# A change to a kernel

A Trainium2 kernel in Tile. Each change is traced through the code before it is run; then its result is given, and at the end why.

## The inputs

From the reference program:

~~~python
kernel_name = 'mk_prb_d1_jaxref_r8_6bbae1'
~~~

The reference program's inputs, by name, type and shape:

~~~text
L0_attn_x: float32 [32, 256, 128]
L0_attn_Wq: float32 [128, 128]
L0_attn_Wk: float32 [128, 128]
L0_attn_Wv: float32 [128, 128]
L0_attn_Wo: float32 [128, 128]
L0_ffn_ln1_w: float32 [128]
L0_ffn_ln1_b: float32 [128]
L0_ffn_in_proj_w: float32 [384, 128]
L0_ffn_in_proj_b: float32 [384]
L0_ffn_out_proj_w: float32 [128, 128]
L0_ffn_out_proj_b: float32 [128]
L0_ffn_ln2_w: float32 [128]
L0_ffn_ln2_b: float32 [128]
L0_ffn_router_w: float32 [8, 128]
L0_ffn_w1: float32 [8, 128, 256]
L0_ffn_w2: float32 [8, 256, 128]
~~~

## The kernel

This version passes the check below.

~~~python
import math
from contextlib import ExitStack
import numpy as np
import concourse.bass as bass
import concourse.tile as tile
from concourse import mybir
from concourse._compat import with_exitstack
from concourse.ap import dram_disjoint_views
F32 = mybir.dt.float32
BF16 = mybir.dt.bfloat16
I32 = mybir.dt.int32
AF = mybir.ActivationFunctionType
ALU = mybir.AluOpType
AX = mybir.AxisListType
PSUM = bass.MemoryType.PSUM
P = 128
NB = 32
SEQ = 256
NH, HD = 16, 8
NE, FF = 8, 256
NCHUNK = 16
NTILE = 64
BLK = 256
NBLK = 2 * NTILE * P // BLK + NE - 1
EPS = 1e-5
NEG = -1.0e30
C_ID = 0
C_PAD = C_ID + P
C_VAR = C_PAD + 2 * P
C_ONE9 = C_VAR + P
C_HALF = C_ONE9 + 1
C_M4 = C_HALF + 2
C_CAUSAL = C_M4 + 4
C_IOTA = C_CAUSAL + 32
C_TRI = C_IOTA + NE
C_ONES = C_TRI + P
C_BLK = C_ONES + P
C_BEFORE = C_BLK + NBLK
C_ALL = C_BEFORE + NE * NE
def constants():
    c = np.zeros((P, C_ALL), np.float32)
    c[:, C_ID:C_ID + P] = np.eye(P)
    for n in range(NH):
        g, m = n // 2 % 2, n // 4 * 2 + n % 2
        for d in range(HD):
            c[8 * n:8 * n + 8, C_PAD + g * P + 16 * m + d] -= 1.0 / HD
            c[8 * n + d, C_PAD + g * P + 16 * m + d] += 1.0
    for m in range(8):
        c[16 * m:16 * m + 8, C_VAR + 16 * m + 8] = 1.0 / (HD - 1)
        c[16 * m + 9, C_ONE9] = 1.0
    p = np.arange(P)
    c[p, C_HALF + (p // 16) % 2] = 1.0
    c[p, C_M4 + (p // 8) % 4] = 1.0
    c[:, C_CAUSAL:C_CAUSAL + 32] = np.where(np.arange(32)[None, :] <= (p % 32)[:, None], 0.0, NEG)
    c[:, C_IOTA:C_IOTA + NE] = np.arange(NE) - NE
    c[:, C_TRI:C_TRI + P] = p[:, None] < p[None, :]
    c[:, C_ONES:C_ONES + P] = 1.0
    c[:, C_BLK:C_BLK + NBLK] = BLK * np.arange(NBLK)
    e = np.arange(NE)
    c[:, C_BEFORE:C_BEFORE + NE * NE] = (e[None, :] < e[:, None]).reshape(1, -1)
    return c
@with_exitstack
def block_kernel(
    ctx: ExitStack,
    tc: tile.TileContext,
    x: bass.AP,
    Wq: bass.AP,
    Wk: bass.AP,
    Wv: bass.AP,
    Wo: bass.AP,
    ln1_w: bass.AP,
    ln1_b: bass.AP,
    in_proj_w: bass.AP,
    in_proj_b: bass.AP,
    out_proj_w: bass.AP,
    out_proj_b: bass.AP,
    ln2_w: bass.AP,
    ln2_b: bass.AP,
    router_w: bass.AP,
    w1: bass.AP,
    w2: bass.AP,
    consts: bass.AP,
    out: bass.AP,
):
    nc = tc.nc
    ctx.enter_context(nc.allow_non_contiguous_dma(reason="vectors over partitions"))
    xv = x.rearrange("s (i c k) e -> i c s (k e)", c=4, k=4)
    cp = ctx.enter_context(tc.tile_pool(name="cp", bufs=1))
    cst = cp.tile([P, C_ALL], F32, name="cst")
    nc.sync.dma_start(cst, consts)
    ident = cst[:, C_ID:C_ID + P]
    cpad = cst[:, C_PAD:C_PAD + 2 * P]
    cvar = cst[:, C_VAR:C_VAR + P]
    one9 = cst[:, C_ONE9:C_ONE9 + 1]
    half = cst[:, C_HALF:C_HALF + 2]
    iota = cst[:, C_IOTA:C_IOTA + NE]
    xnT = cp.tile([P, NCHUNK, 512], F32, name="xnT")
    zx = cp.tile([P, NTILE, P], F32, name="zx")
    lg = cp.tile([P, NTILE, NE], F32, name="lg")
    dp = ctx.enter_context(tc.tile_pool(name="dp", bufs=1, space=bass.MemoryType.DRAM))
    resd = dp.tile([NB, SEQ, P], F32, name="resd")
    xsd = dp.tile([NBLK * BLK, P], F32, name="xsd")
    ysd = dp.tile([NBLK * BLK, P], F32, name="ysd")
    vald = dp.tile([NCHUNK, P, 4, 16 * (HD + 1)], F32, name="vald")
    posd = dp.tile([NB, SEQ, 2], I32, name="posd")
    gated = dp.tile([NB, SEQ, 2], F32, name="gated")
    xsd_views = dram_disjoint_views(xsd, 2 * NTILE)
    rv = resd.rearrange("s (i c k) e -> i c s (k e)", c=4, k=4)
    vec = cp.tile([P, 7], F32, name="vec")
    for n, v in enumerate((ln1_w, ln1_b, ln2_w, ln2_b)):
        nc.gpsimd.dma_start(vec[:, n:n + 1], v.rearrange("(p o) -> p o", o=1))
    nc.gpsimd.dma_start(vec[:, 4:7], in_proj_b.rearrange("(t p) -> p t", p=P))
    l1w, l1b, l2w, l2b = (vec[:, n:n + 1] for n in range(4))
    bq, bk, bv = (vec[:, n:n + 1] for n in range(4, 7))
    bout = cp.tile([P, P], F32, name="bout")
    nc.gpsimd.dma_start(bout, out_proj_b.partition_broadcast(P))
    identb = cp.tile([P, P], BF16, name="identb")
    nc.vector.tensor_copy(identb, ident)
    causalb = cp.tile([P, 32], BF16, name="causalb")
    nc.vector.tensor_copy(causalb, cst[:, C_CAUSAL:C_CAUSAL + 32])
    bk4 = cp.tile([P, 4], F32, name="bk4")
    nc.vector.tensor_scalar(bk4, cst[:, C_M4:C_M4 + 4], bk, None, ALU.mult)
    one9s = cp.tile([P, 2], F32, name="one9s")
    nc.vector.tensor_scalar(one9s, half, one9, None, ALU.mult)
    mhalf = cp.tile([P, 4, 1], F32, name="mhalf")
    nc.vector.memset(mhalf, -0.5)
    wv = cp.tile([P, P], F32, name="wv")
    wo = cp.tile([P, P], F32, name="wo")
    inT = cp.tile([P, 3, P], F32, name="inT")
    outT = cp.tile([P, P], F32, name="outT")
    rT = cp.tile([P, NE], F32, name="rT")
    wqk = cp.tile([P, 2, 2, P], F32, name="wqk")
    bh = ctx.enter_context(tc.tile_pool(name="bh", bufs=2))
    axs = ExitStack()
    ax = axs.enter_context(tc.tile_pool(name="ax", bufs=7))
    def load(i):
        xt = ax.tile([P, 4, P], F32, tag="xt", name=f"xt{i}")
        for c in range(4):
            nc.sync.dma_start(xt[32 * c:32 * c + 32].rearrange("s k e -> s (k e)"), xv[i, c])
        return xt
    AHEAD = 3
    xts = {i: load(i) for i in range(AHEAD)}
    with tc.tile_pool(name="ld", bufs=1) as ld, tc.tile_pool(name="pld", bufs=2, space=PSUM) as pld:
        ipw = ld.tile([P, 3, P], F32, name="ipw")
        nc.scalar.dma_start(ipw, in_proj_w.rearrange("(t p) e -> p t e", p=P))
        opw = ld.tile([P, P], F32, name="opw")
        nc.scalar.dma_start(opw, out_proj_w)
        rw = ld.tile([NE, P], F32, name="rw")
        nc.scalar.dma_start(rw, router_w)
        qkw = ld.tile([P, 2, P], F32, name="qkw")
        nc.scalar.dma_start(qkw[:, 0, :], Wq)
        nc.scalar.dma_start(qkw[:, 1, :], Wk)
        nc.scalar.dma_start(wv, Wv)
        nc.scalar.dma_start(wo, Wo)
        pt = pld.tile([P, 4, P], F32, tag="pt", name="pt0")
        for n in range(3):
            nc.tensor.transpose(pt[:, n, :], ipw[:, n, :], ident)
        nc.tensor.transpose(pt[:, 3, :], opw, ident)
        nc.vector.tensor_copy(inT[:, 0:2, :], pt[:, 0:2, :])
        nc.vector.tensor_copy(
            inT[:, 2, :].rearrange("p (j g d) -> p j g d", j=4, g=4),
            pt[:, 2, :].rearrange("p (g j d) -> p j g d", j=4, g=4),
        )
        nc.vector.tensor_copy(outT, pt[:, 3, :])
        bvs = ld.tile([P, P], F32, name="bvs")
        nc.vector.tensor_copy(bvs, bv.to_broadcast([P, P]))
        pbo = pld.tile([P, P], F32, tag="pt", name="pbo")
        nc.tensor.matmul(pbo, bvs, outT, start=True, stop=True)
        nc.vector.tensor_tensor(bout, bout, pbo, ALU.add)
        pt = pld.tile([P, 4, P], F32, tag="pt", name="pt1")
        nc.tensor.transpose(pt[:, 0, :], qkw[:, 0, :], ident)
        nc.tensor.transpose(pt[:, 1, :], qkw[:, 1, :], ident)
        nc.tensor.transpose(pt[:, 2, 0:NE], rw, ident[0:NE, 0:NE])
        qkT = ld.tile([P, 2, P], F32, name="qkT")
        nc.vector.tensor_copy(qkT, pt[:, 0:2, :])
        nc.vector.tensor_copy(rT, pt[:, 2, 0:NE])
        for n in range(2):
            pw = pld.tile([P, 2 * P], F32, tag="pt", name=f"pw{n}")
            nc.tensor.matmul(pw, qkT[:, n, :], cpad, start=True, stop=True)
            nc.vector.tensor_copy(wqk[:, n].rearrange("p g m -> p (g m)"), pw)
    pu = ctx.enter_context(tc.tile_pool(name="pu", bufs=4, space=PSUM))
    pw = ctx.enter_context(tc.tile_pool(name="pw", bufs=4, space=PSUM))
    def bank_u(shape, name):
        return pu.tile(shape, F32, tag="u", name=name)
    def bank_w(shape, name):
        return pw.tile(shape, F32, tag="w", name=name)
    NV = 3
    vaugs = []
    for n in range(NV):
        va = bh.tile([P, 2, NH, 32], F32, tag=f"va{n}", name=f"va{n}", bufs=1)
        nc.gpsimd.memset(va, 0.0)
        for h in range(2):
            nc.gpsimd.memset(va.rearrange("p i (m h) d -> p (i m) h d", h=2)[:, :, h, 16 + h:17 + h], 1.0)
        vaugs.append(va)
    mts = []
    for n in range(2):
        mt = bh.tile([P, 2, P], F32, tag=f"mt{n}", name=f"mt{n}", bufs=1)
        nc.gpsimd.memset(mt, 0.0)
        mts.append(mt)
    apools = ExitStack()
    a1 = apools.enter_context(tc.tile_pool(name="a1", bufs=1))
    a2 = apools.enter_context(tc.tile_pool(name="a2", bufs=2))
    vs, vbs = [], []
    for n in range(2):
        v = a1.tile([P, 4, 4, 4, HD + 1], F32, tag=f"v{n}", name=f"v{n}")
        nc.gpsimd.memset(v.rearrange("p j k g d -> p (j k g) d")[:, :, HD:HD + 1], 1.0)
        vs.append(v)
        vb = a1.tile([P, 4, 4, 16 * (HD + 1)], F32, tag=f"vb{n}", name=f"vb{n}")
        nc.gpsimd.memset(vb, 0.0)
        vbs.append(vb)
    NZ = 32
    zero = a1.tile([P, 1, NBLK * BLK // NZ], F32, tag="zero", name="zero")
    nc.gpsimd.memset(zero, 0.0)
    xsz = xsd.rearrange("(p r) w -> p (r w)", p=P).rearrange("p (n w) -> p n w", n=NZ)
    def clear(n):
        nc.sync.dma_start(xsz[:, 3 * n:min(3 * n + 3, NZ)], zero.to_broadcast([P, min(3, NZ - 3 * n), NBLK * BLK // NZ]))
    rss, nrm, mvs, zns, hTs, qTs, kbt, scs, prs, pTs, wps, os, oTs, x1s, h2s = ({} for _ in range(15))
    def stats(src, tag, i, bufs=2):
        st = a2.tile([P, 4, 6], F32, tag="st", name=f"st{tag}{i}")
        mv = a2.tile([P, 4, 2], F32, tag=f"mv{tag}", name=f"mv{tag}{i}")
        for k in range(4):
            nc.vector.bn_stats(st[:, k, :], src[:, k, :])
            nc.vector.bn_aggr(mv[:, k, :], st[:, k, :])
        rs = a2.tile([P, 4, 1], F32, tag=f"rs{tag}", name=f"rs{tag}{i}")
        nc.gpsimd.tensor_scalar(rs, mv[:, :, 1:2], EPS, None, ALU.add)
        nc.gpsimd.tensor_tensor(rs, rs, mhalf, ALU.pow)
        return mv, rs
    def measure(i):
        mv, rs = stats(xts[i], "a", i)
        nb = a2.tile([P, 4, 1], F32, tag="nb", name=f"nb{i}")
        nc.gpsimd.tensor_tensor(nb, mv[:, :, 0:1], rs, ALU.mult)
        nc.gpsimd.tensor_scalar(nb, nb, -1.0, None, ALU.mult)
        r2 = a2.tile([P, 4, 1], F32, tag="r2", name=f"r2{i}")
        nc.gpsimd.tensor_tensor(r2, rs, rs, ALU.mult)
        nc.gpsimd.tensor_tensor(r2, r2, mv[:, :, 1:2], ALU.mult)
        nc.gpsimd.tensor_scalar(r2, r2, EPS, None, ALU.add)
        nc.gpsimd.tensor_tensor(r2, r2, mhalf, ALU.pow)
        nrm[i] = rs, nb, r2
    def tokens(i):
        return zx[:, 4 * i:4 * i + 4]
    def norms(i):
        rs, nb, r2 = nrm.pop(i)
        for k in range(4):
            nc.scalar.activation(
                tokens(i)[:, k, :], xts[i][:, k, :], AF.Identity, bias=nb[:, k, :], scale=rs[:, k, :]
            )
        zns[i] = a2.tile([P, 4, P], F32, tag="zn", name=f"zn{i}")
        nc.gpsimd.tensor_tensor(zns[i], tokens(i), r2.to_broadcast([P, 4, P]), ALU.mult)
    def transposed(src, tag, i):
        pt = bank_u([P, 4, P], f"pt{tag}{i}")
        for k in range(4):
            nc.tensor.transpose(pt[:, k, :], src[:, k, :], ident)
        return pt.rearrange("p k t -> p (k t)")
    def turn_in(i):
        nc.scalar.copy(xnT[:, i, :], transposed(tokens(i), "a", i))
        hTs[i] = a2.tile([P, 512], F32, tag="hT", name=f"hT{i}")
        nc.scalar.activation(hTs[i], transposed(zns.pop(i), "b", i), AF.Identity, bias=l1b, scale=l1w)
        nc.gpsimd.tensor_tensor(tokens(i), tokens(i), bout.unsqueeze(1).to_broadcast([P, 4, P]), ALU.add)
    def project_in(i):
        hT = hTs.pop(i)
        pk = bank_u([P, 512], f"pk{i}")
        nc.tensor.matmul(pk, inT[:, 1, :], hT, start=True, stop=True)
        kb = kbt[i] = a2.tile([P, 4, 512], F32, tag="kb", name=f"kb{i}")
        for j in range(4):
            m = cst[:, C_M4 + j:C_M4 + j + 1]
            nc.scalar.activation(kb[:, j, :], pk, AF.Identity, bias=bk4[:, j:j + 1], scale=m)
        pq = bank_u([P, 512], f"pq{i}")
        nc.tensor.matmul(pq, inT[:, 0, :], hT, start=True, stop=True)
        qTs[i] = a2.tile([P, 512], F32, tag="qT", name=f"qT{i}")
        nc.scalar.activation(qTs[i], pq, AF.Identity, bias=bq, scale=1.0)
        pv = bank_u([P, 4, 4, 32], f"pv{i}")
        for k in range(4):
            nc.tensor.matmul(pv[:, :, k, :], hT[:, k * P:(k + 1) * P], inT[:, 2, :], start=True, stop=True)
        nc.scalar.copy(
            vs[i % 2].rearrange("p j k g d -> p (j k g) d")[:, :, 0:HD],
            pv.rearrange("p j k (g d) -> p (j k g) d", d=HD),
        )
        nc.sync.dma_start(vald[i], vs[i % 2].rearrange("p j k g d -> p j (k g d)"))
    def spread(i):
        for j in range(4):
            nc.sync.dma_start(
                vbs[i % 2][32 * j:32 * j + 32, j], vald[i].rearrange("(c t) j w -> j t c w", c=4)[j]
            )
    def scores(i):
        qT, kb = qTs.pop(i), kbt.pop(i)
        sc = scs[i] = [bank_w([P, 4, P], f"sc{i}_{g}") for g in range(4)]
        for g in range(4):
            nc.tensor.matmul(
                sc[g].rearrange("p k (j t) -> p (k j) t", t=32),
                identb,
                causalb.unsqueeze(1).to_broadcast([P, 16, 32]),
                start=True,
                stop=True,
            )
        for k in range(4):
            for g in range(4):
                r = 32 * g
                for c in range(4):
                    o = k * P + 32 * c
                    nc.tensor.matmul(
                        sc[g][32 * c:32 * c + 32, k, :],
                        qT[r:r + 32, o:o + 32],
                        kb[r:r + 32, :, o:o + 32],
                        start=False,
                        stop=True,
                        skip_group_check=True,
                    )
        prs[i] = [
            a2.tile([P, 2, 16, 32], F32, tag=f"pr{h}", name=f"pr{i}_{h}", bufs=1) for h in range(2)
        ]
    def lessened(i, g):
        s = scs[i][g].rearrange("p k (j t) -> p (k j) t", t=32)
        mx = a2.tile([P, 16, 1], F32, tag="mx", name=f"mx{i}_{g}")
        nc.vector.tensor_reduce(mx, s, AX.X, ALU.max)
        nc.vector.tensor_tensor(prs[i][g // 2][:, g % 2], s, mx.to_broadcast([P, 16, 32]), ALU.subtract)
    def exponents(i, h):
        nc.scalar.activation(prs[i][h], prs[i][h], AF.Exp, scale=1.0 / math.sqrt(HD))
    def turn_weights(i, g):
        pT = a2.tile([P, 512], F32, tag="pT", name=f"pT{i}_{g}", bufs=5)
        pr = prs[i][g // 2][:, g % 2].rearrange("p (k j) t -> p k (j t)", k=4)
        nc.scalar.copy(pT, transposed(pr, f"p{g}_", i))
        pTs[i, g] = pT
    def weigh(i):
        vb = vbs[i % 2].rearrange("p j c (k g d) -> p k c g j d", k=4, g=4)
        wps[i] = []
        for h in range(2):
            po = bank_u([P, 2, 4, 4, HD + 1], f"po{i}_{h}")
            wps[i].append(po)
            for k in range(2):
                for g in range(4):
                    for c in range(4):
                        o = (2 * h + k) * P + 32 * c
                        nc.tensor.matmul(
                            po[32 * c:32 * c + 32, k, g],
                            pTs[i, g][:, o:o + 32],
                            vb[:, 2 * h + k, c, g],
                            start=True,
                            stop=True,
                        )
        for g in range(4):
            del pTs[i, g]
    def divide(i):
        o = os[i] = a2.tile([P, 4, P], F32, tag="o", name=f"o{i}", bufs=1)
        ov = o.rearrange("p (h k) (a d) -> p h (k a) d", h=2, d=HD)
        for h, po in enumerate(wps.pop(i)):
            pf = po.rearrange("p k g j d -> p (k g j) d")
            den = a2.tile([P, 32, 1], F32, tag="den", name=f"aden{i}_{h}")
            nc.vector.reciprocal(den, pf[:, :, HD:HD + 1])
            nc.vector.tensor_tensor(ov[:, h], pf[:, :, 0:HD], den.to_broadcast([P, 32, HD]), ALU.mult)
    def turn_out(i):
        oTs[i] = a2.tile([P, 512], F32, tag="oT", name=f"oT{i}", bufs=1)
        nc.scalar.copy(oTs[i], transposed(os.pop(i), "o", i))
    def project_out(i):
        oT = oTs.pop(i)
        px = bank_u([P, 4, P], f"px{i}")
        for k in range(4):
            nc.tensor.matmul(px[:, k, :], oT[:, k * P:(k + 1) * P], outT, start=True, stop=True)
        x1 = x1s[i] = a2.tile([P, 4, P], F32, tag="x1", name=f"x1{i}")
        nc.vector.tensor_tensor(x1, px, tokens(i), ALU.add)
        mvs[i], rss[i] = stats(x1, "c", i)
        xt = xts.pop(i)
        nc.gpsimd.tensor_tensor(xt, xt, x1, ALU.add)
        for c in range(4):
            nc.sync.dma_start(rv[i, c], xt[32 * c:32 * c + 32].rearrange("s k e -> s (k e)"))
    def normalise(i):
        x1, mv, rs = x1s.pop(i), mvs.pop(i), rss.pop(i)
        for k in range(4):
            nc.gpsimd.tensor_scalar(
                tokens(i)[:, k, :], x1[:, k, :], mv[:, k, 0:1], rs[:, k, :], ALU.subtract, ALU.mult
            )
    def turn_normed(i):
        h2s[i] = a2.tile([P, 512], F32, tag="h2", name=f"h2{i}")
        nc.scalar.activation(h2s[i], transposed(tokens(i), "c", i), AF.Identity, bias=l2b, scale=l2w)
    def logits(i):
        pl = bank_u([P, 4, NE], f"pl{i}")
        h2 = h2s.pop(i)
        for k in range(4):
            nc.tensor.matmul(pl[:, k, :], h2[:, k * P:(k + 1) * P], rT, start=True, stop=True)
        nc.vector.tensor_copy(lg[:, 4 * i:4 * i + 4, :], pl)
    def chunk(i):
        return 0 <= i < NCHUNK
    def first_rounds():
        for i in range(-4, NCHUNK):
            if chunk(i + 5) and i + 5 >= AHEAD:
                xts[i + 5] = load(i + 5)
            if 0 <= i < (NZ + 2) // 3:
                clear(i)
            if chunk(i + 2):
                turn_in(i + 2)
            if chunk(i - 1):
                turn_out(i - 1)
            if chunk(i):
                lessened(i, 2)
                lessened(i, 3)
                turn_weights(i, 0)
                turn_weights(i, 1)
                exponents(i, 1)
            if chunk(i + 1):
                spread(i + 1)
            if chunk(i + 2):
                project_in(i + 2)
            if i == NCHUNK - 1:
                project(0)
            if chunk(i - 1):
                project_out(i - 1)
            if chunk(i):
                turn_weights(i, 2)
                turn_weights(i, 3)
            if chunk(i + 3):
                norms(i + 3)
            if chunk(i + 4):
                measure(i + 4)
            if i == NCHUNK - 1:
                variances(0)
                keys(0)
            if chunk(i - 1):
                normalise(i - 1)
            if chunk(i + 1):
                scores(i + 1)
            if i == NCHUNK - 1:
                project(1)
            if chunk(i - 2):
                turn_normed(i - 2)
            if chunk(i + 1):
                lessened(i + 1, 0)
                lessened(i + 1, 1)
                exponents(i + 1, 0)
            if chunk(i):
                weigh(i)
            if i == NCHUNK - 1:
                variances(1)
                keys(1)
            if chunk(i):
                divide(i)
            if chunk(i - 2):
                logits(i - 2)
            if i == NCHUNK - 2:
                gather(0)
    def last_rounds():
        n = NCHUNK - 1
        yield turn_out(n)
        yield turn_normed(n - 1)
        yield project_out(n)
        yield logits(n - 1)
        yield normalise(n)
        yield turn_normed(n)
        yield logits(n)
    xs_all = xnT.rearrange("p i (k c s) -> p i c k s", k=4, c=4)
    NU = 2 * NB
    xs, ot, qas, kas, pps, sqs, exs, pos, oas, res = {}, {}, {}, {}, {}, {}, {}, {}, {}, {}
    def gather(s):
        xs[s] = bh.tile([P, SEQ], F32, tag="xs", name=f"xs{s}", bufs=3)
        nc.gpsimd.tensor_copy(xs[s].rearrange("p (i c k) -> p i c k", c=4, k=4), xs_all[:, :, :, :, s])
    def fetch_residual(s):
        res[s] = b2.tile([P, 2, P], F32, tag="res", name=f"res{s}", bufs=NB // 2 + 4)
        nc.sync.dma_start(res[s], resd[s].rearrange("(i t) e -> t i e", t=P))
    def values(s):
        pv = bank_w([P, 2, P], f"bv{s}")
        for ti in range(2):
            nc.tensor.matmul(pv[:, ti, :], xs[s][:, ti * P:(ti + 1) * P], wv, start=True, stop=True)
        vo = vaugs[s % NV].rearrange("p i (m h) d -> p (i m) h d", h=2)
        pi = pv.rearrange("p i (m h d) -> p (i m) h d", h=2, d=HD)
        for h in range(2):
            nc.scalar.copy(vo[:, :, h, 8 * h:8 * h + 8], pi[:, :, h])
    def project(u):
        s, g = divmod(u, 2)
        pps[u] = pp = bank_w([P, 2, SEQ], f"pp{u}")
        for n in range(2):
            nc.tensor.matmul(pp[:, n, :], wqk[:, n, g, :], xs[s], start=(n == 0), stop=(n == 1))
        sqs[u] = sq = bh.tile([P, 2, SEQ], F32, tag="sq", name=f"sq{u}")
        nc.scalar.activation(sq, pp, AF.Square)
    def variances(u):
        pp = pps[u]
        nc.tensor.matmul(pp, cvar, sqs.pop(u), start=False, stop=True, skip_group_check=True)
        qas[u] = qa = bh.tile([P, SEQ], F32, tag="qa", name=f"qa{u}", bufs=4)
        nc.scalar.copy(qa, pp[:, 0, :])
    def keys(u):
        pp = pps.pop(u)[:, 1, :]
        kas[u] = ka = bh.tile([P, 2, SEQ], F32, tag="ka", name=f"ka{u}", bufs=4)
        nc.vector.tensor_scalar(ka[:, 0, :], pp, one9, half[:, 0:1], ALU.add, ALU.mult)
        nc.scalar.activation(ka[:, 1, :], pp, AF.Identity, bias=one9s[:, 1:2], scale=half[:, 1:2])
    def scores_of(t):
        sm, sT = [], []
        for x in range(2):
            if 0 <= t + LEAD + x < 8 * NU:
                y = t + LEAD + x
                sm.append((y, bank_w([P, 2, SEQ], f"sm{y}")))
            if 0 <= t + x < 8 * NU:
                y = t + x
                sT.append((y, bank_u([P, 2, SEQ], f"sT{y}")))
        for i in range(2):
            for y, sc in sm:
                u, h, r = y // 8, y // 4 % 2, 32 * (y % 4)
                nc.tensor.matmul(
                    sc[:, i, :], qas[u][r:r + 32, i * P:(i + 1) * P], kas[u][r:r + 32, h, :],
                    start=True, stop=True,
                )
            for y, sc in sT:
                u, h, r = y // 8, y // 4 % 2, 32 * (y % 4)
                nc.tensor.matmul(
                    sc[:, i, :], kas[u][r:r + 32, h, i * P:(i + 1) * P], qas[u][r:r + 32, :],
                    start=True, stop=True,
                )
        for y, sc in sm:
            o = 32 * (y % 4) + 16 * (y // 4 % 2) + 9
            nc.vector.tensor_reduce(mts[y // 8 % 2][:, :, o:o + 1], sc, AX.X, ALU.max, negate=True)
        for y, sc in sT:
            exs[y] = b2.tile([P, 2, SEQ], F32, tag="ex", name=f"ex{y}", bufs=10)
            nc.scalar.activation(exs[y], sc, AF.Exp, scale=1.0 / HD)
    def lessen(u):
        pm_ = bank_w([P, 2, P], f"pm{u}")
        for si in range(2):
            nc.tensor.transpose(pm_[:, si, :], mts[u % 2][:, si, :], ident)
        nc.vector.tensor_tensor(qas[u], qas[u], pm_.rearrange("p i s -> p (i s)"), ALU.add)
    def weigh_head(u, h):
        s, g = divmod(u, 2)
        if h == 0:
            pos[u] = bank_u([P, SEQ], f"pav{u}")
        for ti in range(2):
            for j in range(4):
                nc.tensor.matmul(
                    pos[u][32 * j:32 * j + 32, :],
                    vaugs[s % NV][:, ti, 4 * j + 2 * g + h, :],
                    exs[8 * u + 4 * h + j][:, ti, :],
                    start=(h == 0 and ti == 0),
                    stop=(h == 1 and ti == 1),
                )
        if h == 1:
            oas[u] = b2.tile([P, SEQ], F32, tag="oa", name=f"oa{u}")
            nc.scalar.copy(oas[u], pos.pop(u))
    def divide_unit(u):
        s, g = divmod(u, 2)
        pt = bank_u([P, 2, P], f"pt{u}")
        oa = oas.pop(u)
        for si in range(2):
            nc.tensor.transpose(pt[:, si, :], oa[:, si * P:(si + 1) * P], ident)
        ptv = pt.rearrange("p i (j r) -> p (i j) r", r=32)
        den = b2.tile([P, 8, 2], F32, tag="den", name=f"den{u}")
        nc.vector.reciprocal(den, ptv[:, :, 16:18])
        if g == 0:
            ot[s] = b2.tile([P, 2, P], F32, tag="ot", name=f"ot{s}")
        nc.vector.tensor_tensor(
            ot[s].rearrange("p i (j g h d) -> p (i j) g h d", g=2, h=2, d=HD)[:, :, g],
            ptv[:, :, 0:16].rearrange("p a (h d) -> p a h d", d=HD),
            den.unsqueeze(3).to_broadcast([P, 8, 2, HD]),
            ALU.mult,
        )
    def turn(s):
        pt = bank_w([P, 2, P], f"po{s}")
        o = ot.pop(s)
        for si in range(2):
            nc.tensor.transpose(pt[:, si, :], o[:, si, :], ident)
        oT = b2.tile([P, SEQ], F32, tag="oT", name=f"boT{s}")
        nc.vector.tensor_copy(oT, pt.rearrange("p i s -> p (i s)"))
        return oT
    def close(s, oT):
        py = bank_w([P, 2, P], f"py{s}")
        for i in range(2):
            nc.tensor.matmul(py[:, i, :], oT[:, i * P:(i + 1) * P], wo, start=True, stop=True)
        nc.vector.tensor_tensor(res[s], res[s], py, ALU.add)
        part(s)
    gt = {}
    def r_tile(name, *shape, dt=F32):
        gt[name] = r1.tile([P, *shape], dt, tag=name, name=name)
        return gt[name]
    all8 = [P, NTILE, NE]
    io = iota.unsqueeze(1).to_broadcast(all8)
    def over8(ap):
        return ap.to_broadcast(all8)
    def first_max(src, m, oh):
        t = gt["t"]
        yield nc.vector.tensor_reduce(m, src, AX.X, ALU.max)
        yield nc.vector.tensor_tensor(t, src, over8(m), ALU.is_equal)
        yield nc.vector.tensor_tensor(t, t, io, ALU.mult)
        yield nc.vector.tensor_reduce(gt["m"], t, AX.X, ALU.min)
        yield nc.vector.tensor_tensor(oh, io, over8(gt["m"]), ALU.is_equal)
    def route():
        m = r_tile("m", NTILE, 1)
        t = r_tile("t", NTILE, NE)
        gates = r_tile("gates", NTILE, 2)
        oh1, oh2 = r_tile("oh1", NTILE, NE), r_tile("oh2", NTILE, NE)
        yield nc.vector.tensor_reduce(m, lg, AX.X, ALU.max)
        yield nc.vector.tensor_tensor(lg, lg, over8(m), ALU.subtract)
        yield nc.scalar.activation(lg, lg, AF.Exp)
        yield nc.vector.tensor_reduce(m, lg, AX.X, ALU.add)
        yield nc.vector.reciprocal(m, m)
        yield nc.vector.tensor_tensor(lg, lg, over8(m), ALU.mult)
        yield from first_max(lg, gates[:, :, 0:1], oh1)
        yield nc.vector.scalar_tensor_tensor(lg, oh1, -2.0, lg, ALU.mult, ALU.add)
        yield from first_max(lg, gates[:, :, 1:2], oh2)
        a, b = r_tile("cnt0", NTILE, NE), r_tile("cnt1", NTILE, NE)
        yield nc.vector.tensor_tensor(a, oh1, oh2, ALU.add)
        d = 1
        while d < NTILE:
            yield nc.vector.tensor_tensor(b[:, d:], a[:, d:], a[:, 0:NTILE - d], ALU.add)
            yield nc.gpsimd.tensor_copy(b[:, 0:d], a[:, 0:d])
            a, b = b, a
            d *= 2
        pc = bank_w([P, 2, NE], "pc")
        nc.tensor.matmul(pc[:, 0, :], cst[:, C_TRI:C_TRI + P], a[:, NTILE - 1, :], start=True, stop=True)
        nc.tensor.matmul(pc[:, 1, :], cst[:, C_ONES:C_ONES + P], a[:, NTILE - 1, :], start=True, stop=True)
        n8 = r_tile("n8", 2, NE)
        yield nc.vector.tensor_copy(n8, pc)
        cmp1 = r_tile("cmp1", NE, NBLK)
        blks = cst[:, C_BLK:C_BLK + NBLK]
        yield nc.vector.tensor_tensor(
            cmp1,
            n8[:, 1, :].unsqueeze(2).to_broadcast([P, NE, NBLK]),
            blks.unsqueeze(1).to_broadcast([P, NE, NBLK]),
            ALU.is_gt,
        )
        nb = r_tile("nb", NE, 1)
        yield nc.vector.tensor_reduce(nb, cmp1, AX.X, ALU.add)
        yield nc.vector.tensor_scalar(nb, nb, float(BLK), None, ALU.mult)
        cmp2 = r_tile("cmp2", NE, NE)
        before = cst[:, C_BEFORE:C_BEFORE + NE * NE].rearrange("p (a b) -> p a b", b=NE)
        yield nc.vector.tensor_tensor(
            cmp2, before, nb.rearrange("p e o -> p o e").to_broadcast([P, NE, NE]), ALU.mult
        )
        base = r_tile("base", NE, 1)
        yield nc.vector.tensor_reduce(base, cmp2, AX.X, ALU.add)
        yield nc.vector.tensor_tensor(nb, base, nb, ALU.add)
        yield nc.vector.tensor_tensor(
            cmp1.rearrange("p e n -> p (e n)").rearrange("p (n e) -> p n e", e=NE),
            blks.unsqueeze(2).to_broadcast([P, NBLK, NE]),
            nb.rearrange("p e o -> p o e").to_broadcast([P, NBLK, NE]),
            ALU.is_ge,
        )
        eb = r_tile("eb", NBLK, 1)
        yield nc.vector.tensor_reduce(
            eb, cmp1.rearrange("p e n -> p (e n)").rearrange("p (n e) -> p n e", e=NE), AX.X, ALU.add
        )
        ebi = r_tile("ebi", NBLK, 1, dt=I32)
        yield nc.vector.tensor_scalar(ebi, eb, float(NE - 1), None, ALU.min)
        yield nc.vector.tensor_tensor(
            n8[:, 0, :], n8[:, 0, :], base.rearrange("p e o -> p (e o)"), ALU.add
        )
        yield nc.vector.tensor_scalar(n8[:, 0, :], n8[:, 0, :], -1.0, None, ALU.add)
        yield nc.vector.tensor_tensor(a, a, n8[:, 0:1, :].to_broadcast(all8), ALU.add)
        posi = r_tile("posi", NTILE, 2, dt=I32)
        for n, oh in enumerate((oh1, oh2)):
            yield nc.vector.tensor_tensor(oh, oh, a, ALU.mult)
            yield nc.vector.tensor_reduce(m, oh, AX.X, ALU.add)
            yield nc.vector.tensor_copy(posi[:, :, n:n + 1], m)
        for name, dram, src, dt in (("posb", posd, posi, I32), ("gateb", gated, gates, F32)):
            dv = dram.rearrange("s (i c k) u -> c s i (k u)", c=4, k=4)
            for c in range(4):
                nc.sync.dma_start(dv[c], src[32 * c:32 * c + 32].rearrange("p (i k) u -> p i (k u)", k=4))
            dst = r_tile(name, NB, 2, 2, dt=dt)
            for ti in range(2):
                nc.sync.dma_start(dst[:, :, ti, :], dram[:, ti * P:(ti + 1) * P, :].rearrange("s t u -> t s u"))
        for n in range(2):
            for k in range(NTILE):
                yield nc.gpsimd.indirect_dma_start(
                    xsd_views[n * NTILE + k],
                    bass.IndirectOffsetOnAxis(ap=posi[:, k, n:n + 1], axis=0),
                    zx[:, k, :],
                    None,
                )
    xb, wb, hb, yb = {}, {}, {}, {}
    def fetch(n):
        xb[n] = c2.tile([P, 2, P], F32, tag="xb", name=f"xb{n}", bufs=5)
        nc.gpsimd.dma_start(xb[n], xsd[n * BLK:(n + 1) * BLK].rearrange("(p j) w -> p j w", j=2))
        e = nc.sync.value_load(gt["ebi"][0:1, n, :], min_val=0, max_val=NE - 1)
        w1b = c2.tile([P, FF], F32, tag="w1b", name=f"w1b{n}", bufs=5)
        w2b = c2.tile([P, 2, P], F32, tag="w2b", name=f"w2b{n}", bufs=5)
        nc.sync.dma_start(w1b, w1[bass.ds(e, 1)].rearrange("o p f -> p (o f)"))
        nc.sync.dma_start(w2b, w2[bass.ds(e, 1)].rearrange("o (f p) h -> p (o f) h", p=P))
        wb[n] = w1b, w2b
    def enter(n):
        px = bank_u([P, 2, P], f"px{n}")
        for j in range(2):
            nc.tensor.transpose(px[:, j, :], xb[n][:, j, :], ident)
        del xb[n]
        hb[n] = c2.tile([P, BLK], F32, tag="xT", name=f"xT{n}")
        nc.scalar.activation(
            hb[n], px.rearrange("p j t -> p (j t)"), AF.Identity, bias=l2b, scale=l2w
        )
    def hidden(n):
        ph = bank_w([P, 2, BLK], f"ph{n}")
        xT = hb.pop(n)
        for f in range(2):
            nc.tensor.matmul(ph[:, f, :], wb[n][0][:, f * P:(f + 1) * P], xT, start=True, stop=True)
        yb[n] = c2.tile([P, 2, BLK], F32, tag="ge", name=f"ge{n}")
        nc.scalar.activation(yb[n], ph, AF.Gelu)
    def leave(n):
        pe = bank_u([P, 2, P], f"pe{n}")
        ge, w2b = yb.pop(n), wb.pop(n)[1]
        for j in range(2):
            for f in range(2):
                nc.tensor.matmul(
                    pe[:, j, :], ge[:, f, j * P:(j + 1) * P], w2b[:, f, :], start=(f == 0), stop=(f == 1)
                )
        ye = c2.tile([P, 2, P], F32, tag="ye", name=f"ye{n}", bufs=3)
        nc.vector.tensor_copy(ye, pe)
        nc.gpsimd.dma_start(ysd[n * BLK:(n + 1) * BLK].rearrange("(p j) h -> p j h", j=2), ye)
    def experts():
        for n in range(4):
            fetch(n)
        for n in range(-2, NBLK):
            if n >= 0 and n + 4 < NBLK:
                fetch(n + 4)
            if n + 2 < NBLK:
                enter(n + 2)
            if 0 <= n + 1 < NBLK:
                hidden(n + 1)
            if n >= 0:
                leave(n)
    yg = {}
    left = {s: 2 for s in range(NB)}
    def part(s):
        left[s] -= 1
        if left[s] == 0:
            nc.sync.dma_start(out[s].rearrange("(i t) e -> t i e", t=P), res.pop(s))
    def combine():
        for s in range(NB + BEHIND):
            if s < NB:
                yg[s] = b2.tile([P, 2, 2, P], F32, tag="yg", name=f"yg{s}", bufs=BEHIND + 1)
                for ti in range(2):
                    for n in range(2):
                        yield nc.gpsimd.indirect_dma_start(
                            yg[s][:, ti, n, :],
                            None,
                            ysd,
                            bass.IndirectOffsetOnAxis(ap=gt["posb"][:, s, ti, n:n + 1], axis=0),
                        )
            if s >= BEHIND:
                z = s - BEHIND
                while z not in res:
                    yield True
                y = yg.pop(z)
                for ti in range(2):
                    for n in range(2):
                        nc.vector.scalar_tensor_tensor(
                            res[z][:, ti, :], y[:, ti, n, :], gt["gateb"][:, z, ti, n:n + 1], res[z][:, ti, :],
                            ALU.mult, ALU.add,
                        )
                part(z)
    BEHIND = 2
    LEAD = 14
    oTb = {}
    todo = []
    def some(n):
        while n > 0 and todo:
            if next(todo[0], None) is None:
                todo.pop(0)
            else:
                n -= 1
    def step(t):
        u, x = divmod(t, 8)
        scores_of(t)
        if x == 0:
            if u % 2 == 1 and 0 <= (u - 3) // 2 < NB:
                oTb[(u - 3) // 2] = turn((u - 3) // 2)
            if u % 2 == 0 and 0 <= (u - 4) // 2 < NB:
                close((u - 4) // 2, oTb.pop((u - 4) // 2))
            if 0 <= u - 1 < NU:
                weigh_head(u - 1, 1)
        if x == 2:
            if u % 2 == 1 and 0 <= u // 2 + 1 < NB:
                values(u // 2 + 1)
            if 0 <= u - 1 < NU:
                divide_unit(u - 1)
            if 0 <= u + 1 < NU:
                lessen(u + 1)
        if x == 4:
            if 2 <= u + 3 < NU:
                project(u + 3)
            if 0 <= u < NU:
                weigh_head(u, 0)
            if u % 2 == 0 and 0 <= u // 2 + 2 < NB:
                gather(u // 2 + 2)
            if u % 2 == 0 and 0 <= u // 2 < NB:
                fetch_residual(u // 2)
        if x == 6 and 2 <= u + 3 < NU:
            variances(u + 3)
            keys(u + 3)
    with tc.manual_schedule():
        first_rounds()
        rest = last_rounds()
        for t in range(-LEAD, 0, 2):
            next(rest, None)
            step(t)
        assert next(rest, 0) == 0
        apools.close()
        axs.close()
        r1 = ctx.enter_context(tc.tile_pool(name="r1", bufs=1))
        b2 = ctx.enter_context(tc.tile_pool(name="b2", bufs=2))
        c2 = ctx.enter_context(tc.tile_pool(name="c2", bufs=2))
        todo.append(route())
        for t in range(0, 8 * NU + 20, 2):
            u, x = divmod(t, 8)
            if u == NU // 2 and x == 0:
                some(1000)
                experts()
                todo.append(combine())
            if u < NU // 2:
                some((2, 1, 1, 0)[x // 2] if t < 96 else (3, 3, 2, 0)[x // 2])
            else:
                some((1, 1, 1, 2)[x // 2])
            step(t)
        some(1000)
_INS = [
    "L0_attn_x", "L0_attn_Wq", "L0_attn_Wk", "L0_attn_Wv", "L0_attn_Wo", "L0_ffn_ln1_w", "L0_ffn_ln1_b",
    "L0_ffn_in_proj_w", "L0_ffn_in_proj_b", "L0_ffn_out_proj_w", "L0_ffn_out_proj_b", "L0_ffn_ln2_w",
    "L0_ffn_ln2_b", "L0_ffn_router_w", "L0_ffn_w1", "L0_ffn_w2",
]
def kernel(**inputs):
    import concourse.bacc as _bacc
    from concourse.bass_utils import run_bass_kernel_spmd as _run
    nc = _bacc.Bacc("TRN2", target_bir_lowering=False, num_devices=1)
    arrays, args = {}, []
    for name, a in [*((n, inputs[n]) for n in _INS), ("consts", constants())]:
        a = np.ascontiguousarray(a)
        arrays[f"in_{name}_dram"] = a
        args.append(nc.dram_tensor(f"in_{name}_dram", a.shape, mybir.dt.from_np(a.dtype), kind="ExternalInput").ap())
    args.append(nc.dram_tensor("out_0_dram", (NB, SEQ, P), F32, kind="ExternalOutput").ap())
    with tile.TileContext(nc) as tc:
        block_kernel(tc, *args)
    r = _run(nc, [arrays], core_ids=[0])
    return r.results[0]["out_0_dram"]
~~~

## The check

Each version is built for the chip and then run in the instruction-level simulator with its race detector on. The run must end, and the outputs must be finite and agree with the reference within bounds. A version can fail by a data race, a semaphore race, a deadlock, NaN or inf, wrong values, a read of memory that it has not written, or a refusal by the build. The simulator fills memory that was never written with NaN and refuses most reads of bytes that still belong to an earlier tile. Tile gives a tile its slot at its first write; tiles of one tag take their slots in the order in which the code first writes them, while other ready work may be reordered; a deadlock over slots is found when the kernel is built.

## Change 1, to the kernel above

~~~diff
--- before.py
+++ after.py
@@ -87,7 +87,6 @@
     xv = x.rearrange("s (i c k) e -> i c s (k e)", c=4, k=4)
     cp = ctx.enter_context(tc.tile_pool(name="cp", bufs=1))
     cst = cp.tile([P, C_ALL], F32, name="cst")
-    nc.sync.dma_start(cst, consts)
     ident = cst[:, C_ID:C_ID + P]
     cpad = cst[:, C_PAD:C_PAD + 2 * P]
     cvar = cst[:, C_VAR:C_VAR + P]
@@ -107,23 +106,14 @@
     xsd_views = dram_disjoint_views(xsd, 2 * NTILE)
     rv = resd.rearrange("s (i c k) e -> i c s (k e)", c=4, k=4)
     vec = cp.tile([P, 7], F32, name="vec")
-    for n, v in enumerate((ln1_w, ln1_b, ln2_w, ln2_b)):
-        nc.gpsimd.dma_start(vec[:, n:n + 1], v.rearrange("(p o) -> p o", o=1))
-    nc.gpsimd.dma_start(vec[:, 4:7], in_proj_b.rearrange("(t p) -> p t", p=P))
     l1w, l1b, l2w, l2b = (vec[:, n:n + 1] for n in range(4))
     bq, bk, bv = (vec[:, n:n + 1] for n in range(4, 7))
     bout = cp.tile([P, P], F32, name="bout")
-    nc.gpsimd.dma_start(bout, out_proj_b.partition_broadcast(P))
     identb = cp.tile([P, P], BF16, name="identb")
-    nc.vector.tensor_copy(identb, ident)
     causalb = cp.tile([P, 32], BF16, name="causalb")
-    nc.vector.tensor_copy(causalb, cst[:, C_CAUSAL:C_CAUSAL + 32])
     bk4 = cp.tile([P, 4], F32, name="bk4")
-    nc.vector.tensor_scalar(bk4, cst[:, C_M4:C_M4 + 4], bk, None, ALU.mult)
     one9s = cp.tile([P, 2], F32, name="one9s")
-    nc.vector.tensor_scalar(one9s, half, one9, None, ALU.mult)
     mhalf = cp.tile([P, 4, 1], F32, name="mhalf")
-    nc.vector.memset(mhalf, -0.5)
     wv = cp.tile([P, P], F32, name="wv")
     wo = cp.tile([P, P], F32, name="wo")
     inT = cp.tile([P, 3, P], F32, name="inT")
@@ -138,21 +128,34 @@
         for c in range(4):
             nc.sync.dma_start(xt[32 * c:32 * c + 32].rearrange("s k e -> s (k e)"), xv[i, c])
         return xt
-    AHEAD = 3
-    xts = {i: load(i) for i in range(AHEAD)}
-    with tc.tile_pool(name="ld", bufs=1) as ld, tc.tile_pool(name="pld", bufs=2, space=PSUM) as pld:
-        ipw = ld.tile([P, 3, P], F32, name="ipw")
-        nc.scalar.dma_start(ipw, in_proj_w.rearrange("(t p) e -> p t e", p=P))
-        opw = ld.tile([P, P], F32, name="opw")
+    pu = ctx.enter_context(tc.tile_pool(name="pu", bufs=4, space=PSUM))
+    pw = ctx.enter_context(tc.tile_pool(name="pw", bufs=4, space=PSUM))
+    def bank_u(shape, name):
+        return pu.tile(shape, F32, tag="u", name=name)
+    def bank_w(shape, name):
+        return pw.tile(shape, F32, tag="w", name=name)
+    late = xnT[:, NCHUNK - 2:NCHUNK].rearrange("p i t -> p (i t)").rearrange("p (n m) -> p n m", m=P)
+    ipw, opw, qkw, rw, bvs = late[:, 0:3], late[:, 3], late[:, 4:6], late[0:NE, 6], late[:, 7]
+    qkT = zx[:, NTILE - 2:NTILE]
+    def loads():
+        xts[0] = load(0)
+        for n, v in enumerate((ln1_w, ln1_b, ln2_w, ln2_b)):
+            nc.scalar.dma_start(vec[:, n:n + 1], v.rearrange("(p o) -> p o", o=1))
+        nc.scalar.dma_start(vec[:, 4:7], in_proj_b.rearrange("(t p) -> p t", p=P))
+        nc.sync.dma_start(cst, consts)
+        nc.sync.dma_start(ipw, in_proj_w.rearrange("(t p) e -> p t e", p=P))
         nc.scalar.dma_start(opw, out_proj_w)
-        rw = ld.tile([NE, P], F32, name="rw")
-        nc.scalar.dma_start(rw, router_w)
-        qkw = ld.tile([P, 2, P], F32, name="qkw")
-        nc.scalar.dma_start(qkw[:, 0, :], Wq)
-        nc.scalar.dma_start(qkw[:, 1, :], Wk)
-        nc.scalar.dma_start(wv, Wv)
-        nc.scalar.dma_start(wo, Wo)
-        pt = pld.tile([P, 4, P], F32, tag="pt", name="pt0")
+        nc.scalar.dma_start(bout, out_proj_b.partition_broadcast(P))
+        xts[1] = load(1)
+        nc.sync.dma_start(qkw[:, 0, :], Wq)
+        nc.sync.dma_start(qkw[:, 1, :], Wk)
+        nc.sync.dma_start(rw, router_w)
+        xts[2] = load(2)
+        nc.sync.dma_start(wv, Wv)
+        nc.sync.dma_start(wo, Wo)
+    def set_in():
+        nc.vector.tensor_scalar(bk4, cst[:, C_M4:C_M4 + 4], bk, None, ALU.mult)
+        pt = bank_u([P, 4, P], "pt0")
         for n in range(3):
             nc.tensor.transpose(pt[:, n, :], ipw[:, n, :], ident)
         nc.tensor.transpose(pt[:, 3, :], opw, ident)
@@ -162,59 +165,47 @@
             pt[:, 2, :].rearrange("p (g j d) -> p j g d", j=4, g=4),
         )
         nc.vector.tensor_copy(outT, pt[:, 3, :])
-        bvs = ld.tile([P, P], F32, name="bvs")
         nc.vector.tensor_copy(bvs, bv.to_broadcast([P, P]))
-        pbo = pld.tile([P, P], F32, tag="pt", name="pbo")
+        pbo = bank_u([P, P], "pbo")
         nc.tensor.matmul(pbo, bvs, outT, start=True, stop=True)
         nc.vector.tensor_tensor(bout, bout, pbo, ALU.add)
-        pt = pld.tile([P, 4, P], F32, tag="pt", name="pt1")
+    def set_rest():
+        pt = bank_w([P, 4, P], "pt1")
         nc.tensor.transpose(pt[:, 0, :], qkw[:, 0, :], ident)
         nc.tensor.transpose(pt[:, 1, :], qkw[:, 1, :], ident)
         nc.tensor.transpose(pt[:, 2, 0:NE], rw, ident[0:NE, 0:NE])
-        qkT = ld.tile([P, 2, P], F32, name="qkT")
         nc.vector.tensor_copy(qkT, pt[:, 0:2, :])
         nc.vector.tensor_copy(rT, pt[:, 2, 0:NE])
         for n in range(2):
-            pw = pld.tile([P, 2 * P], F32, tag="pt", name=f"pw{n}")
-            nc.tensor.matmul(pw, qkT[:, n, :], cpad, start=True, stop=True)
-            nc.vector.tensor_copy(wqk[:, n].rearrange("p g m -> p (g m)"), pw)
-    pu = ctx.enter_context(tc.tile_pool(name="pu", bufs=4, space=PSUM))
-    pw = ctx.enter_context(tc.tile_pool(name="pw", bufs=4, space=PSUM))
-    def bank_u(shape, name):
-        return pu.tile(shape, F32, tag="u", name=name)
-    def bank_w(shape, name):
-        return pw.tile(shape, F32, tag="w", name=name)
+            pb = bank_w([P, 2 * P], f"pqkw{n}")
+            nc.tensor.matmul(pb, qkT[:, n, :], cpad, start=True, stop=True)
+            nc.vector.tensor_copy(wqk[:, n].rearrange("p g m -> p (g m)"), pb)
+        nc.vector.tensor_scalar(one9s, half, one9, None, ALU.mult)
     NV = 3
-    vaugs = []
-    for n in range(NV):
-        va = bh.tile([P, 2, NH, 32], F32, tag=f"va{n}", name=f"va{n}", bufs=1)
-        nc.gpsimd.memset(va, 0.0)
-        for h in range(2):
-            nc.gpsimd.memset(va.rearrange("p i (m h) d -> p (i m) h d", h=2)[:, :, h, 16 + h:17 + h], 1.0)
-        vaugs.append(va)
-    mts = []
-    for n in range(2):
-        mt = bh.tile([P, 2, P], F32, tag=f"mt{n}", name=f"mt{n}", bufs=1)
-        nc.gpsimd.memset(mt, 0.0)
-        mts.append(mt)
+    vaugs = [bh.tile([P, 2, NH, 32], F32, tag=f"va{n}", name=f"va{n}", bufs=1) for n in range(NV)]
+    mts = [bh.tile([P, 2, P], F32, tag=f"mt{n}", name=f"mt{n}", bufs=1) for n in range(2)]
+    def set_second(n):
+        if n < NV:
+            va = vaugs[n]
+            nc.gpsimd.memset(va, 0.0)
+            for h in range(2):
+                nc.gpsimd.memset(va.rearrange("p i (m h) d -> p (i m) h d", h=2)[:, :, h, 16 + h:17 + h], 1.0)
+        if n < 2:
+            nc.gpsimd.memset(mts[n], 0.0)
     apools = ExitStack()
     a1 = apools.enter_context(tc.tile_pool(name="a1", bufs=1))
     a2 = apools.enter_context(tc.tile_pool(name="a2", bufs=2))
-    vs, vbs = [], []
-    for n in range(2):
-        v = a1.tile([P, 4, 4, 4, HD + 1], F32, tag=f"v{n}", name=f"v{n}")
-        nc.gpsimd.memset(v.rearrange("p j k g d -> p (j k g) d")[:, :, HD:HD + 1], 1.0)
-        vs.append(v)
-        vb = a1.tile([P, 4, 4, 16 * (HD + 1)], F32, tag=f"vb{n}", name=f"vb{n}")
-        nc.gpsimd.memset(vb, 0.0)
-        vbs.append(vb)
+    vs = [a1.tile([P, 4, 4, 4, HD + 1], F32, tag=f"v{n}", name=f"v{n}") for n in range(2)]
+    vbs = [a1.tile([P, 4, 4, 16 * (HD + 1)], F32, tag=f"vb{n}", name=f"vb{n}") for n in range(2)]
+    def set_values(n):
+        nc.gpsimd.memset(vs[n].rearrange("p j k g d -> p (j k g) d")[:, :, HD:HD + 1], 1.0)
+        nc.gpsimd.memset(vbs[n], 0.0)
     NZ = 32
     zero = a1.tile([P, 1, NBLK * BLK // NZ], F32, tag="zero", name="zero")
-    nc.gpsimd.memset(zero, 0.0)
     xsz = xsd.rearrange("(p r) w -> p (r w)", p=P).rearrange("p (n w) -> p n w", n=NZ)
     def clear(n):
         nc.sync.dma_start(xsz[:, 3 * n:min(3 * n + 3, NZ)], zero.to_broadcast([P, min(3, NZ - 3 * n), NBLK * BLK // NZ]))
-    rss, nrm, mvs, zns, hTs, qTs, kbt, scs, prs, pTs, wps, os, oTs, x1s, h2s = ({} for _ in range(15))
+    xts, rss, nrm, mvs, zns, hTs, qTs, kbt, scs, prs, pTs, wps, os, oTs, x1s, h2s = ({} for _ in range(16))
     def stats(src, tag, i, bufs=2):
         st = a2.tile([P, 4, 6], F32, tag="st", name=f"st{tag}{i}")
         mv = a2.tile([P, 4, 2], F32, tag=f"mv{tag}", name=f"mv{tag}{i}")
@@ -362,10 +353,10 @@
         nc.gpsimd.tensor_tensor(xt, xt, x1, ALU.add)
         for c in range(4):
             nc.sync.dma_start(rv[i, c], xt[32 * c:32 * c + 32].rearrange("s k e -> s (k e)"))
-    def normalise(i):
+    def normalise(i, eng=nc.gpsimd):
         x1, mv, rs = x1s.pop(i), mvs.pop(i), rss.pop(i)
         for k in range(4):
-            nc.gpsimd.tensor_scalar(
+            eng.tensor_scalar(
                 tokens(i)[:, k, :], x1[:, k, :], mv[:, k, 0:1], rs[:, k, :], ALU.subtract, ALU.mult
             )
     def turn_normed(i):
@@ -380,8 +371,17 @@
     def chunk(i):
         return 0 <= i < NCHUNK
     def first_rounds():
-        for i in range(-4, NCHUNK):
-            if chunk(i + 5) and i + 5 >= AHEAD:
+        loads()
+        nc.vector.memset(mhalf, -0.5)
+        measure(0)
+        nc.gpsimd.tensor_copy(identb, ident)
+        nc.gpsimd.tensor_copy(causalb, cst[:, C_CAUSAL:C_CAUSAL + 32])
+        norms(0)
+        set_in()
+        measure(1)
+        set_values(0)
+        for i in range(-2, NCHUNK):
+            if chunk(i + 5):
                 xts[i + 5] = load(i + 5)
             if 0 <= i < (NZ + 2) // 3:
                 clear(i)
@@ -406,6 +406,12 @@
             if chunk(i):
                 turn_weights(i, 2)
                 turn_weights(i, 3)
+            if i == -2:
+                set_rest()
+                set_values(1)
+                nc.gpsimd.memset(zero, 0.0)
+            if 3 <= i < 3 + NV:
+                set_second(i - 3)
             if chunk(i + 3):
                 norms(i + 3)
             if chunk(i + 4):
@@ -442,7 +448,7 @@
         yield turn_normed(n - 1)
         yield project_out(n)
         yield logits(n - 1)
-        yield normalise(n)
+        yield normalise(n, nc.vector)
         yield turn_normed(n)
         yield logits(n)
     xs_all = xnT.rearrange("p i (k c s) -> p i c k s", k=4, c=4)
@@ -481,10 +487,11 @@
         nc.scalar.activation(ka[:, 1, :], pp, AF.Identity, bias=one9s[:, 1:2], scale=half[:, 1:2])
     def scores_of(t):
         sm, sT = [], []
+        for x in range(2 if t >= 0 else 4 if t % 4 == 2 and t < -2 else 2 if t == -2 else 0):
+            if t + LEAD + x < 8 * NU:
+                y = t + LEAD + x
+                sm.append((y, (bank_w if x < 2 else bank_u)([P, 2, SEQ], f"sm{y}")))
         for x in range(2):
-            if 0 <= t + LEAD + x < 8 * NU:
-                y = t + LEAD + x
-                sm.append((y, bank_w([P, 2, SEQ], f"sm{y}")))
             if 0 <= t + x < 8 * NU:
                 y = t + x
                 sT.append((y, bank_u([P, 2, SEQ], f"sT{y}")))
~~~

### Trace

1. Hunks, in order.
   - `cst` load, `vec`/`bout` loads, `identb`, `causalb`, `bk4`, `one9s` and `mhalf` writes leave the preamble.
   - PSUM pools `pu`, `pw` (4 bufs each) open earlier. Pools `ld` and `pld` go.
   - Scratch becomes `late` (chunks 14, 15 of `xnT`) and `qkT` (tiles 62, 63 of `zx`).
   - `loads`, `set_in`, `set_rest`, `set_second`, `set_values` hold the moved work. `xts` joins the dict list.
   - `normalise` takes an engine; the last one uses `nc.vector`.
   - `first_rounds` gets a prologue and runs from -2.
   - `scores_of` regroups the sm tiles for t < 0 and puts some in tag `u`.

2. Names. The tuple holds xts, rss, nrm, mvs, zns, hTs, qTs, kbt, scs, prs, pTs, wps, os, oTs, x1s, h2s: 16, matching `range(16)`. `load` is defined above; `loads` looks up `xts` only when called from `first_rounds`, after the assignment. `bank_w` closes over `pw`, and the old loop variable `pw` is now `pb`, so nothing rebinds the pool.

3. Views. `late` is [128, 2, 512] flattened to 1024 and split to n=8, m=128. ipw takes 0..2, opw 3, qkw 4..5, rw row 6 on partitions 0..7, bvs 7. No overlap. `qkT` is `zx[:, 62:64]`, [128, 2, 128], equal to `pt[:, 0:2, :]`.

4. Can the scratch be overwritten before its last read, or scratch bytes be taken as data? `turn_in(i + 2)` writes `xnT[:, 14, :]` at i=12 and chunk 15 at i=13; `norms(15)` writes zx tiles 60..63 at i=12. The last scratch reads are in `set_rest` at i=-2. These are ordinary tile accesses, so the write-after-read edges are tracked. `gather(0)` reads all of `xnT` at i=14, after both real writes. `route` reads zx later still. Closed.

5. Prologue against first reads.
   - `measure(0)` reads xts[0], loaded first in `loads`, and `mhalf`, memset one line above.
   - `norms(0)` uses nrm[0] and fills zns[0].
   - `set_in` reads `vec`, `cst`, ipw, opw, all loaded; it writes bk4, inT, outT, bvs and adds into `bout`, whose DMA is earlier in the code.
   - At i=-2, `turn_in(0)` reads tokens(0), zns[0], ident and the finished `bout`; `project_in(0)` reads inT and bk4, then vs[0], whose ones column was set by `set_values(0)`.

6. Trip alignment. At i=-2: load(3), turn_in(0), project_in(0), the `set_rest` block, norms(1), measure(2). measure(1) stands in the prologue, so norms(1) has its operands. At i=-1: load(4), turn_in(1), spread(0), project_in(1), norms(2), measure(3), scores(0), lessened(0, 0..1), exponents(0, 0). vbs[0] was zeroed in the prologue; vs[1] and vbs[1] are set at i=-2, before project_in(1) at i=-1 and spread(1) at i=0. At i=0 `clear(0)` reads `zero`, memset at i=-2. `scores(0)` reads identb and causalb, copied in the prologue after the cst load. Middle trip i=5: load(10), turn_in(7), norms(8), measure(9), as before. Last, i=15: no load, and project(0) reads `wqk` from set_rest.

7. Later readers: `rT` is first read in logits(0) at i=2, written at i=-2. `one9s` is read in keys(0) at i=15. `wv` and `wo` come in `loads`.

8. Second-stage constants. `set_second(i - 3)` runs at i=3, 4, 5: va0 with mt0, va1 with mt1, va2. `values(0)` is at t=-6 (u=-1, x=2, -1//2+1=0); mts are first written by a reduce at t=-14. Both come after. The memset of mts covers columns the reduce never writes, which `lessen` transposes. Written.

9. Slots of `ax` (7). load(i+5) needs the slot of chunk i-2, whose last access is the residual DMA in project_out(i-2) on trip i-1. Earlier in code order, so no cycle. `rsa` (2 bufs): measure(2) reuses slot 0, whose reader norms(0) is earlier.

10. PSUM. Eight banks: 4 `u` and 4 `w`. Before, `pld` was released before they opened; now nothing else takes PSUM. `set_in` uses two u tiles, both evacuated at once. `set_rest` uses three w tiles before scores(0) takes four at i=-1; each is copied out in set_rest. pt0 is [128, 4, 128] F32 = 2048 bytes, one bank. pt1 has only `pt[:, 2, 0:NE]` of its third block written, and only that is read.

11. The regrouped scores. The conditional gives: t=-14, 4 tiles (y 0..3); t=-12, 0; t=-10, since -10 % 4 = 2, y 4..7; t=-8, 0; t=-6, y 8..11; t=-4, 0; t=-2, 2 tiles, y 12, 13. Then t=0 gives 14, 15. All y once, no hole. Would a unit's maximum be used incomplete? `lessen(0)` is at t=-6 after y 0..7 by t=-10; `lessen(1)` is at t=2 and y 15 is at t=0. qas and kas for units 0 and 1 exist from i=15. Unit 2 is first met at t=2, y 16, and its keys are made at t=-2. mts[0] is rewritten only from t=2, after lessen(0).

12. Could the extra u tiles jam the pool? At t=-14 `turn_out(15)` takes one u tile and copies it out, then y 2 and 3 take two; no long-lived `pos` exists before t=4. Each sm tile's releasing reduce stands in the same `scores_of`. First writes go y0, y1, y2, y3, matching tile order within each tag. All waits point backwards in code order, so no deadlock.

13. Operand rules. `nc.gpsimd.tensor_copy(identb, ident)` is SBUF to SBUF with a cast by an engine, not a DMA. The moved gpsimd loads of `vec` and `bout` keep F32 on both sides and neither accumulate nor transpose, which the Trainium skill's DMA page allows on the scalar queue; the broadcast repeats only the source. `normalise(n, nc.vector)` has one SBUF tensor and two F32 [P, 1] scalars, satisfying the same-dtype rule on the VectorE page.

14. Generator count. `last_rounds` yields 7 times and the loop from -14 to -2 calls `next` 7 times, so `assert next(rest, 0) == 0` holds. normalise(15) is still before turn_normed(15).

15. Space: `ld` is gone and no SBUF tile was added, so the total does not grow. Pool nesting bh, ax, a1, a2 keeps the closing order `apools` then `axs`.

16. Weighing. No fault was found. The riskiest new access is the scratch inside `xnT` and `zx`; it closes because `turn_in(14)` and `norms(15)` first write there at i=12 as tracked accesses. The next risk is the regrouped `sm` loop, closed by the full count of y. The forecast is that the version passes.

Verdict before the run: it passes the check (chance of passing: 90 in 100).

### Result

The version passed the check. It also gave the right result on a Trainium2 chip.

## Why change 1 passed

A near version read memory that it had not written, or went out of bounds:

~~~text
RuntimeError: Attempt to read data for sbuf tensor v1_107 (id: 29) accessed memory that's partially uninitialized
~~~

From that version to this one:

~~~diff
--- before.py
+++ after.py
@@ -409,5 +409,4 @@
             if i == -2:
                 set_rest()
-            if i == -1:
                 set_values(1)
                 nc.gpsimd.memset(zero, 0.0)
~~~

The easiest break is the order of the memsets that left the preamble. `project_in(1)` runs at i=-1. Its `nc.scalar.copy` fills only `[:, :, 0:HD]` of `vs[1]`, columns 0 to 7 of 9. Then `nc.sync.dma_start(vald[i], vs[i % 2]...)` reads all 9. The ninth column comes only from the memset of `[:, :, HD:HD + 1]` in `set_values(1)`. This version calls it under `if i == -2:`, one trip ahead.

The near version called it under `if i == -1:`. That block stands after `if chunk(i + 2): project_in(i + 2)` in the loop body, so the first DMA of `vs[1]` came before the memset in program order. Tracked dependencies keep the written order; they do not pull a later write ahead of a read. The message names `v1_107` as "partially uninitialized", which fits a tile with 8 of 9 columns written; the only code that reads `vs[1]` is that DMA. The rule that memory must be written before it is read is stated by the check and enforced by the message.

`vs[0]` is served by `set_values(0)` in the prologue, and `zero` is set at i=-2, before `clear(0)` at i=0. The borrowed scratch in `xnT` and `zx` has its last reads in `set_rest` at i=-2, and is first overwritten with data at i=12.

The trace in hindsight. The forecast was right. Step 6 decided it: it puts `vs[1]` and `vbs[1]` at i=-2 and lists `project_in(1)` at i=-1. It does not spell out that the copy leaves the ninth column to the memset, though step 5 names that "ones column" for `vs[0]`. Recounted and correct: 16 dicts, 7 yields against 7 trips, y 0 to 15 covered once by t=0, two u tiles in `set_in`, three w tiles in `set_rest`. One detail of step 4 is false: `gather(0)` does not read all of `xnT`. It takes only `xs_all[:, :, :, :, 0]`, one column in 32 of every chunk. The conclusion stands, since both real writes still come before it. The pass settles for the build the open point of slot order in step 12 and for the simulator that of the scratch in step 4; the chip run gave the right result too.

To carry over. When memsets of constant columns move from a preamble into a software-pipelined loop, find the first trip whose body reads the whole tile, and check that the memset stands before that read in program order, within the same trip too.
